# A change to a kernel

A Trainium2 kernel in raw Bass. Each change is traced through the code before it is run; then its result is given, and at the end why.

## The inputs

From the reference program:

~~~python
kernel_name = 'mk_gps_d2_gnn_r8_309ef2'
~~~

The reference program's inputs, by name, type and shape:

~~~text
x: float32 [1250, 1024]
src: int32 [20000]
dst: int32 [20000]
edge_type_2: int32 [20000]
L0_gnn_W: float32 [1024, 1024]
L0_gnn_b: float32 [1024]
L0_mix_W_qkv: float32 [1024, 3072]
L0_mix_gamma: float32 [1024]
L0_mix_beta: float32 [1024]
L0_mix_W_out: float32 [1024, 1024]
L0_mix_b_out: float32 [1024]
L0_ffn_w_gate: int32 [384, 1024]
L0_ffn_w_up: int32 [384, 1024]
L0_ffn_w_down: int32 [1024, 384]
L1_gnn_ln_weight: float32 [1024]
L1_gnn_W_rel: float32 [2, 1024, 286]
L1_gnn_W_root: float32 [1024, 286]
L1_gnn_conv_bias: float32 [286]
L1_gnn_wo_weight: float32 [286, 1024]
L1_mix_w_qkv: float32 [3072, 1024]
L1_mix_w_out: float32 [1024, 1024]
L1_mix_b_out: float32 [1024]
L1_ffn_Wg: float32 [1024, 8]
L1_ffn_W1: float32 [8, 1024, 256]
L1_ffn_b1: float32 [8, 256]
L1_ffn_W2: float32 [8, 256, 1024]
L1_ffn_b2: float32 [8, 1024]
~~~

## The kernel

This version passes the check below. Parts that the changes do not touch are left out, as marked.

~~~python
from contextlib import ExitStack
import numpy as np
import concourse.bass as bass
from concourse import mybir
F32 = mybir.dt.float32
F16 = mybir.dt.float16
I16 = mybir.dt.int16
I32 = mybir.dt.int32
U32 = mybir.dt.uint32
ALU = mybir.AluOpType
ACT = mybir.ActivationFunctionType
AX = mybir.AxisListType
NODES, DIM, EDGES = 1250, 1024, 20000
TN, NT = 128, 10
NP = TN * NT
LAST = NODES - TN * (NT - 1)
KD = DIM // 128
HEADS, DH = 16, 64
PAIRS = HEADS // 2
CH = ((0, 512), (512, 512), (1024, NODES - 1024))
# ... lines 21 to 24 left out
NE, HE = 8, 256
SROWS, SS, BS = 96, 2.0**8, 2.0**4
EP, ET = 125, EDGES // 125
ST = 512
NB = NT * NREL
# ... lines 30 to 33 left out
XS, WS, QS, VS, OS0 = 2.0**10, 2.0**8, 2.0**3, 2.0**6, 2.0**6
PS = QS * QS * DH**0.5
OS1, GS, AS, HS, YS = 2.0**4, 2.0**6, 2.0**6, 2.0**4, 2.0**4
SLOTS = [("mix0_qkv", 3 * PAIRS // 2), ("gnn0", 4), ("mix0_out", 4), ("ffn_up", 3), ("ffn_down", 1),
         ("gnn1", 3), ("gnn1_out", 1), ("mix1_qkv", PAIRS), ("mix1_out", 4), ("moe", 2 * NE)]
ATT = 6 + 6 * NT
TILES = [("mix0", PAIRS * ATT + PAIRS // 2 * NT), ("gnn0", 4 * NT), ("mix0_out", 4 * NT), ("agg0", 2 * NT), ("ffn_up", 18),
         ("ffn_down", 2 * NT), ("gnn1", 5 * NT), ("gnn1_out", 2 * NT), ("mix1", PAIRS * 18),
         ("mix1_out", 4 * NT), ("gate", 30), ("moe", 26 * NE - 6)]
TURNS = [("ln0", NT), ("lnO", NT), ("agg0", 2 * NT), ("ln1", NT), ("ln2", NT), ("gnn1", NT), ("tO", NT), ("ln3", NT)]
def firsts(table):
    at, out = 0, {}
    for name, n in table:
        out[name] = at
# ... lines 48 to 54 stand in the diff
        self.eng, self.sem, self.base, self.local, self.reg, self.per = eng, sem, 0, 0, None, 0
    def value(self):
        v = self.base + self.local
        return v if self.reg is None else self.reg * self.per + v
    def link(self, ins):
        ins.then_inc(self.sem, 1)
        self.local += 1
        self.eng.wait_ge(self.sem, self.value())
# ... lines 63 to 70 left out
def build_program(nc, A, out):
    with ExitStack() as ctx:
# ... lines 73 to 90 left out
        SCR, S1 = 40960, 10240
        R0 = region("R0", SCR + 10240)
        R2 = region("R2", 40960)
        R1 = region("R1", 40960)
        WR = region("WR", 12288 + 4 * 6144)
        SR = region("SR", S1 + 29000)
        XTh, XTl = R0(0, F16, KD, NP), R0(20480, F16, KD, NP)
        OT0h, OT0l = R2(0, F16, KD, NP), R2(20480, F16, KD, NP)
        X = R1(0, F32, NT, DIM, parts=TN)
        O0 = X
        O1 = R2(0, F32, NT, DIM, parts=TN)
# ... lines 102 to 140 left out
        ATh = [SR(S1 + 10240 + 5120 * s, F16, NT, TN, parts=TN) for s in range(2)]
        ATl = [SR(S1 + 12800 + 5120 * s, F16, NT, TN, parts=TN) for s in range(2)]
        HTh, HTl = R2(0, F16, 3, NP), R2(7680, F16, 3, NP)
        sg = [R2(15360 + 2048 * s, F32, 512) for s in range(2)]
        hf = [R2(19456 + 2048 * s, F32, 512) for s in range(2)]
        Hh = [SR(S1, F16, NT, FFP, parts=TN), SR(S1 + 11520, F16, NT, FFP, parts=TN)]
        Hl = [SR(S1 + 5760, F16, NT, FFP, parts=TN), R0(SCR, F16, NT, FFP, parts=TN)]
        y = SR(S1 + 17280, F32, NT, FFP, parts=TN)
        Bi = [R2(15360 * s, I16, NT, 2 * TN, parts=TN) for s in range(2)]
        Bh = [R2(15360 * s + 5120, F16, NT, 2 * TN, parts=TN) for s in range(2)]
        Bl = [R2(15360 * s + 10240, F16, NT, 2 * TN, parts=TN) for s in range(2)]
        ye = R2(0, F32, NT, FFP, parts=TN)
        yTh, yTl = R2(12032, F16, 3, NP), R2(19712, F16, 3, NP)
        cbias = R2(30720, F32, FF, parts=TN)
        qf = [SR(S1 + 5120 * s, F32, NP) for s in range(2)]
# ... lines 156 to 175 stand in the diff
        mv = sb("mv", [TN, NT, 2], F32)
        rstd = sb("rstd", [TN, NT], F32)
        veps = sb("veps", [TN, NT], F32)
        halves = sb("halves", [TN, NT], F32)
        negm = sb("negm", [TN, NT], F32)
        units = sb("units", [128, 4], F32)
        tick = sb("tick", [TN, 2], F32)
# ... lines 183 to 206 left out
        evac = sem("evac")
# ... lines 208 to 216 left out
        z_ready = sem("z_ready")
        turn_done = sem("turn_done")
        turn_hi = sem("turn_hi")
        turn_lo = sem("turn_lo")
# ... lines 221 to 234 left out
        x_biased = sem("x_biased")
# ... lines 236 to 256 left out
        b1_ready, b2_clear, b2_loaded, b2_split = sem("b1_ready"), sem("b2_clear"), sem("b2_loaded"), sem("b2_split")
# ... lines 258 to 260 left out
        def load(eng, n, dst, src):
            if not isinstance(n, int) or n > 0:
                eng.wait_ge(w_split, n)
            eng.dma_start(dst, src).then_inc(w_loaded, 16)
# ... lines 265 to 278 left out
        def piped(make, copy, eng, chain=None, per=0):
            make(0, 0)
            with eng.Fori(0, NT // 2 - 1) as j:
                if chain:
                    chain.enter(j, per)
                for s in range(2):
                    make(j * 2 + (s + 1), 1 - s)
                    copy(j * 2 + s, s)
            if chain:
                chain.leave(NT // 2 - 1)
            make(NT - 1, 1)
            copy(NT - 2, 0)
            copy(NT - 1, 1)
        NORM0 = {"ln0": 0, "lnO": NT, "ln1": 2 * NT, "ln2": 3 * NT, "ln3": 4 * NT}
        def norm_stats(ch, i, tile):
            s = i % 2
            nc.vector.bn_stats(stats[:, s, 0], tile[:, 0:512])
            ch.link(nc.vector.bn_stats(stats[:, s, 1], tile[:, 512:1024]))
            ch.add(nc.vector.tensor_copy(tick[:, 1:2], tick[:, 0:1]))
            nc.vector.bn_aggr(mv[:, i], stats[:, s].rearrange("p a b -> p (a b)")).then_inc(mv_ready, 1)
        def norm_scale(pool, ch, stage, i):
            pool.wait_ge(mv_ready, NORM0[stage] + i + 1)
            at = slice(i, i + 1)
            ch.add(nc.gpsimd.tensor_tensor(negm[:, at], mv[:, i, 0:1], units[0:TN, 0:1], ALU.mult))
            ch.link(nc.gpsimd.tensor_tensor(veps[:, at], mv[:, i, 1:2], units[0:TN, 1:2], ALU.add))
            ch.link(nc.gpsimd.tensor_tensor(rstd[:, at], veps[:, at], halves[:, 0:1], ALU.pow))
            nc.gpsimd.tensor_tensor(nbias[:, at], negm[:, at], rstd[:, at], ALU.mult).then_inc(st_ready, 1)
        def turn_lows(dve, stage, i, s, hi, lo, scale):
            dve.wait_ge(turn_hi, i + (H0[stage] + 1))
            nc.vector.scalar_tensor_tensor(nodes_of(lo, i), turn_view(s), scale, nodes_of(hi, i),
                                           ALU.mult, ALU.subtract).then_inc(turn_lo, 1)
        def norm_dve(dve, ch, stage, hi, lo, scale, src=X):
            for i in range(NT + 1):
                if i < NT:
                    norm_stats(ch, i, src[:, i])
                if i >= 1:
                    turn_lows(dve, stage, i - 1, (i - 1) % 2, hi, lo, scale)
        def norm_one(act, stage, i, src=X, signal=None):
            act.wait_ge(st_ready, NORM0[stage] + i + 1)
            nc.scalar.activation(z[i % 2][:, 0:DIM], src[:, i], ACT.Identity, bias=nbias[:, i:i + 1],
                                 scale=rstd[:, i:i + 1]).then_inc(signal or z_ready, 1)
        def copy_one(act, stage, i, hi, scale):
            act.wait_ge(turn_done, TURN0[stage] + i + 1)
            nc.scalar.activation(nodes_of(hi, i), turn_view(i % 2), ACT.Copy, scale=scale).then_inc(turn_hi, 1)
        def norm_act(act, stage, hi, scale, src=X):
# ... lines 324 to 342 stand in the diff
                for s in range(2):
                    pe.wait_ge(z_ready, j * 2 + (Z0[stage] + s + 1))
                    pe.wait_ge(turn_lo, j * 2 + (r0 + s - 1))
                    turn8(s)
            for i in range(6, NT):
                pe.wait_ge(z_ready, Z0[stage] + i + 1)
                pe.wait_ge(turn_lo, r0 + i - 1)
                turn8(i % 2)
# ... lines 351 to 360 stand in the diff
                pe.wait_ge(evac, T - 3)
        def three(o, terms):
            n, first = len(terms), None
            for k, (ah, al, bh, bl) in enumerate(terms):
                m = nc.tensor.matmul(o, ah, bh, start=(k == 0), stop=False)
                first = first or m
# ... lines 367 to 369 left out
        def gemm_nodes(pe, n, T, b, s, xh, xl, nk, width, chunks, kparts=None, tiles=range(NT)):
            pe.wait_ge(w_split, n + 1)
            kp = kparts or [128] * nk
            Wh, Wl = (w[s][:, 0:nk * width * chunks].rearrange("p (k n) -> p k n", k=nk) for w in (wh, wl))
            for i in tiles:
                for c in range(chunks):
                    t = i * chunks + c
                    wait_ring(pe, T + t)
                    cols, at = slice(c * width, (c + 1) * width), slice(i * TN, (i + 1) * TN)
                    x, m = three(ps[0:TN, (b + t) % 4, 0:width],
                                 [(xh[0:kp[k], k, at], xl[0:kp[k], k, at], Wh[0:kp[k], k, cols], Wl[0:kp[k], k, cols])
                                  for k in range(nk)])
                    if t == 0:
                        x.then_inc(slot_begun, 1)
                    m.then_inc(mm_done, 1)
        def unit(pe, n, t, o, xh, xl, i):
            pe.wait_ge(w_split, n + 1)
            Wh, Wl = (w[n % 2][:, 0:2048].rearrange("p (k n) -> p k n", k=KD) for w in (wh, wl))
            at = slice(i * TN, (i + 1) * TN)
            x, m = three(o, [(xh[:, k, at], xl[:, k, at], Wh[:, k], Wl[:, k]) for k in range(KD)])
            if t % NT == 0:
                x.then_inc(slot_begun, 1)
            m.then_inc(mm_done, 1)
        def g_unit(pe, u):
            T = TILE0["gnn0"] + u
            wait_ring(pe, T)
# ... lines 396 to 406 stand in the diff
        def out_loop(eng, stage, tile_stage, body):
            n0, T0 = SLOT0[stage], TILE0[tile_stage]
            with eng.Fori(0, 2) as j:
                for s in range(2):
                    body(j * 2 + (n0 + s), j * (2 * NT) + (T0 + s * NT), (T0 + s * NT) % 4, s, j * 2 + s)
        def add_to_x(dve, T, b, i, cols, scale):
            dve.wait_ge(mm_done, T + 1)
            x = X[:, i, cols]
            nc.vector.scalar_tensor_tensor(x, ps[0:TN, b % 4, 0:x.shape[1]], scale, x,
                                           ALU.mult, ALU.add).then_inc(evac, 1)
# ... lines 417 to 424 left out
        def v0_pe(pe, d, T):
            n = SLOT0["mix0_qkv"] + 3 * d
            pe.wait_ge(w_split, n + 1)
            W = [w[n % 2][:, 0:2048].rearrange("p (k n) -> p k n", k=KD) for w in (wh, wl)]
            for i in range(NT):
                wait_ring(pe, T + i)
                at = slice(i * TN, (i + 1) * TN)
# ... lines 432 to 436 left out
        def v0_act(act, d, T):
            if d >= 2:
                act.wait_ge(p_used, (d - 1) * 120)
            for i in range(NT):
                act.wait_ge(mm_done, T + i + 1)
                nc.scalar.activation(Vst[d % 2][:, i, :, 0:DH],
                                     ps[0:TN, (T + i) % 4, 0:256].rearrange("p (h d) -> p h d", h=4), ACT.Copy,
                                     scale=VS / (XS * WS)).then_inc(hi_done, 1)
        def v0_dve(dve, d, T):
            for i in range(NT):
                dve.wait_ge(hi_done, T + i + 1)
                nc.vector.scalar_tensor_tensor(
                    Vst[d % 2][:, i, :, DH:128], ps[0:TN, (T + i) % 4, 0:256].rearrange("p (h d) -> p h d", h=4),
                    VS / (XS * WS), Vst[d % 2][:, i, :, 0:DH], ALU.mult, ALU.subtract).then_inc(evac, 1)
        def qk0_pe(pe, p, T):
            n = SLOT0["mix0_qkv"] + 3 * (p // 2) + 1 + p % 2
            pe.wait_ge(w_split, n + 1)
            W = [w[n % 2][:, 0:2048].rearrange("p (k j n) -> p k j n", k=KD, j=2) for w in (wh, wl)]
# ... lines 455 to 463 left out
        def qk0_act(act, p, T):
            for j in range(2):
                for c, (off, w) in enumerate(CH):
# ... lines 467 to 470 left out
                    nc.scalar.activation(scr[2 * j][:, off:off + w], ps[:, (T + t) % 4, 0:w], ACT.Copy,
                                         scale=QS / (XS * WS)).then_inc(hi_done, 1)
        def qk0_dve(dve, p, T):
            for j in range(2):
                for c, (off, w) in enumerate(CH):
                    t = 3 * j + c
                    dve.wait_ge(hi_done, T + (t + 1))
                    nc.vector.scalar_tensor_tensor(scr[2 * j + 1][:, off:off + w], ps[:, (T + t) % 4, 0:w],
                                                   QS / (XS * WS), scr[2 * j][:, off:off + w],
                                                   ALU.mult, ALU.subtract).then_inc(evac, 1)
# ... lines 481 to 494 left out
        def attn_pe(pe, p, T, s):
            units = [(g, kb) for g in range(6) for kb in range(NT)]
            V, v0 = values_of(p)
            def score(u):
                g, kb = units[u]
                h, c = GROUPS[g]
                off, w = CH[c]
# ... lines 502 to 510 left out
            for u in range(60):
# ... lines 512 to 515 left out
                off, w = CH[c]
# ... lines 517 to 537 left out
        def attn_act(act, p, T, s):
            for u in range(60):
                g, kb = divmod(u, NT)
                h, c = GROUPS[g]
                off, w = CH[c]
# ... lines 543 to 554 left out
        def acc_act(act, p, g):
            h, c = GROUPS[g]
            off, w = CH[c]
# ... lines 558 to 562 left out
        def fold_act(act, p, h):
            act.wait_ge(fold_done, p * 2 + (h + 1))
            nc.scalar.activation(
                O0[:, :, bass.ds(p * 128 + h * DH, DH)].rearrange("p (a b) d -> p a b d", a=2),
                pt[0:TN, 1, :, 0:5 * DH].rearrange("p a (b d) -> p a b d", d=DH), ACT.Copy).then_inc(fold_out, 1)
        def attn_dve(dve, p, T, s):
            for u in range(6 * NT):
                w, r = CH[GROUPS[u // NT][1]][1], rows_of(u % NT)
                dve.wait_ge(hi_done, T + (u + 1))
                nc.vector.scalar_tensor_tensor(Pl[u % 4][0:r, 0:w], ps[0:r, (T + u) % 4, 0:w], 0.0, Ph[u % 4][0:r, 0:w],
                                               ALU.max, ALU.subtract).then_inc(evac, 1)
# ... lines 574 to 587 left out
        def pairs1(eng, first, second, chain=None, per=0):
            T0 = TILE0["mix1"]
# ... lines 590 to 605 left out
        def experts(eng, up, down):
# ... lines 607 to 610 left out
            e, T = NE - 2, MT1 + 26 * (NE - 2)
# ... lines 612 to 614 left out
        def up_slot(e):
            return SLOT0["moe"] if isinstance(e, int) and e == 0 else e * 2 + (SLOT0["moe"] - 1)
        def moe_up_pe(pe, e, T, s, b=None):
            b = T if b is None else b
            pe.wait_ge(w_split, up_slot(e) + 1)
            par = 0 if isinstance(e, int) and e == 0 else 1
            W = [w[par][:, 0:2048].rearrange("p (k n) -> p k n", k=KD) for w in (wh, wl)]
# ... lines 622 to 628 stand in the diff
            n = e * 2 + (SLOT0["moe"] + 2) if not lastone else SLOT0["moe"] + 2 * NE - 1
            gemm_nodes(pe, n, T, b, 1 if lastone else 0, MHh[s], MHl[s], 2, 512, 2)
        def soft_tiles(soft, p, T, b, s):
            for t in range(13):
                if t < 3:
                    w = CH[t][1]
                    view = lambda a, w=w: a[:, 0:w]
# ... lines 636 to 640 left out
        def _(pe):
            pe.wait_ge(const_ready, 1)
            for i in range(NT):
                pe.wait_ge(z_ready, i + 1)
                if i >= 2:
                    pe.wait_ge(turn_lo, i - 1)
                turn8(i % 2)
            pe.wait_ge(e_total, 1)
            pe.wait_ge(turn_lo, NT)
# ... lines 650 to 653 left out
            r0 = TURN0["lnO"]
            for i in range(NT):
                for u in range(max(2, 4 * i), 4 * i + 4):
                    g_unit(pe, u)
                pe.wait_ge(z_ready, Z0["lnO"] + i + 1)
                pe.wait_ge(turn_lo, r0 + i - 1)
                turn8(i % 2)
            T0 = TILE0["mix0_out"]
            pe.wait_ge(turn_lo, r0 + NT)
            pe.wait_ge(evac, T0)
            for st in range(NST):
# ... lines 665 to 673 left out
                if st in OUTS_AT:
                    u = OUTS_AT.index(st)
                    if u >= 2:
                        pe.wait_ge(evac, T0 + u - 1)
                    unit(pe, SLOT0["mix0_out"] + u // NT, u, out_bank(u), OT0h, OT0l, u % NT)
            T0, r0 = TILE0["agg0"], TURN0["agg0"]
            pe.wait_ge(b_free, NST)
            def turn(i, s):
                pe.wait_ge(z_ready, i + (Z0["agg0"] + 1))
                for a in range(2):
                    pe.wait_ge(turn_lo, i * 2 + (r0 + a - 1))
# ... lines 685 to 689 left out
            def gather(i, s):
                pe.wait_ge(at_lo, i + 1)
                pe.wait_ge(g_back, 16)
                for c in range(2):
                    wait_ring(pe, i * 2 + (T0 + c))
# ... lines 695 to 720 left out
            n0, T0, r0 = SLOT0["gnn1"], TILE0["gnn1"], TURN0["ln2"]
# ... lines 722 to 724 left out
            def turn2(i):
                pe.wait_ge(z_ready, Z0["ln2"] + i + 1)
                pe.wait_ge(turn_lo, r0 + i - 1)
                turn8(i % 2)
            def root(i):
                pe.wait_ge(turn_lo, r0 + i + 1)
# ... lines 731 to 744 left out
            with pe.Fori(0, NT // 2) as q:
                for r in range(NREL):
                    pe.wait_ge(c_lo, q * 2 + (r + 1))
                    for l in range(2):
                        t = 3 * NT + 2 * r + l
                        wait_ring(pe, q * 4 + (T0 + t))
                        at = slice(l * TN, (l + 1) * TN)
# ... lines 752 to 756 left out
            r0 = TURN0["gnn1"]
            for i in range(NT):
                pe.wait_ge(turn_lo, r0 + i - 1)
                for k in range(3):
                    t = nc.tensor.transpose(pt[:, i % 2, 0, k * TN:(k + 1) * TN],
                                            y[:, i, YOFF[k]:YOFF[k] + 128], ident[0:TN, 0:TN])
                t.then_inc(turn_done, 1)
            pe.wait_ge(turn_lo, r0 + NT)
            n = SLOT0["gnn1_out"]
            gemm_nodes(pe, n, TILE0["gnn1_out"], TILE0["gnn1_out"], n % 2, yTh, yTl, 3, 512, 2)
            T0 = TILE0["mix1"]
# ... lines 768 to 774 stand in the diff
                    _, m = three(ps[0:TN, (b + 3 + i) % 4, 0:256],
                                 [(XTh[:, k, at], XTl[:, k, at], W[0][:, k, 128:384], W[1][:, k, 128:384])
                                  for k in range(KD)])
                    m.then_inc(mm_done, 1)
            def attend1(p, T, b, s):
                pe.wait_ge(k_done, p * 13 + 13)
                for i in range(NT):
# ... lines 782 to 785 left out
                for a in range(5):
                    wait_ring(pe, T + a)
                    for l in range(2):
                        i = 2 * a + l
                        m = nc.tensor.matmul(ps[0:TN, (b + a) % 4, l * 130:(l + 1) * 130],
                                             qf[s][:, i * TN:(i + 1) * TN], kvs[:, s], start=True, stop=True)
# ... lines 792 to 809 stand in the diff
            for a in range(3):
                t = TILE0["gate"] + 7 + a
                wait_ring(pe, t)
                for l in range(4 if a < 2 else 2):
                    m = nc.tensor.matmul(ps[0:SROWS, t % 4, l * TN:(l + 1) * TN], gsx[:, 4 * a + l],
                                         ident_h, start=True, stop=True)
                m.then_inc(mm_done, 1)
            pe.wait_ge(evac, TILE0["gate"] + 10)
            pe.wait_ge(b2_split, 1)
            for i in range(NT):
                for c in range(2):
                    t = TILE0["gate"] + 10 + 2 * i + c
                    wait_ring(pe, t)
                    nc.tensor.matmul(ps[0:TN, t % 4, :], scT[:, i * TN:(i + 1) * TN],
                                     b2s[:, c * 512:(c + 1) * 512], start=True, stop=True).then_inc(mm_done, 1)
            experts(pe, moe_up_pe, moe_down_pe)
        @block.scalar
        def _(act):
            for i in range(-1, NT):
                if i + 1 < NT:
# ... lines 830 to 833 left out
                    nc.scalar.activation(z[s][:, 0:DIM], xt(i + 1), ACT.Identity, bias=nbias[:, i + 1:i + 2],
                                         scale=rstd[:, i + 1:i + 2]).then_inc(z_ready, 1)
                if i >= 0:
                    act.wait_ge(turn_done, i + 1)
                    nc.scalar.activation(nodes_of(XTh, i), turn_view(i % 2), ACT.Copy, scale=XS).then_inc(turn_hi, 1)
            mix0(act, v0_act, qk0_act, attn_act)
            r0 = TURN0["lnO"]
            def norm(i):
                norm_one(act, "lnO", i, O0, z_normed)
            def g_high(u):
# ... lines 844 to 846 left out
                nc.scalar.activation(gstage[u % 4][:, 0], gtmp[u % 2], ACT.Copy, scale=GS).then_inc(g_hi, 1)
            for i in range(2):
                norm(i)
            for i in range(NT):
                for u in range(4 * i, 4 * i + 4):
                    g_high(u)
                act.wait_ge(turn_done, r0 + i + 1)
                nc.scalar.activation(nodes_of(OT0h, i), turn_view(i % 2), ACT.Copy, scale=OS0).then_inc(turn_hi, 1)
# ... lines 855 to 858 left out
            for st in range(NST):
# ... lines 860 to 862 left out
                nc.scalar.activation(rw[st % 2], pb[st % 2][0:TN, 0:BW], ACT.Copy).then_inc(rows_out, 1)
            T0, r0 = TILE0["agg0"], TURN0["agg0"]
            with act.Fori(0, NT // 2) as j:
                for s in range(2):
                    i = j * 2 + s
                    act.wait_ge(t_ready, i + 1)
                    act.wait_ge(mm_done, i * 2 + (T0 - 2))
                    nc.scalar.activation(ATh[s], t32, ACT.Copy).then_inc(at_hi, 1)
            act.wait_ge(bc_saved, 16)
            norm_act(act, "ln1", XTh, XS)
            for u in range(9):
# ... lines 874 to 878 left out
                nc.scalar.activation(sg[u % 2][:, 0:w], ps[:, T % 4, 0:w], ACT.Silu,
                                     scale=1.0 / (127.0 * XS)).then_inc(sg_ready, 1)
            for i in range(NT):
# ... lines 882 to 885 left out
                act.wait_ge(z_ready, Z0["ln2"] + i + 1)
# ... lines 887 to 890 left out
            T0 = TILE0["gnn1"] + NT
# ... lines 892 to 900 left out
            with act.Fori(0, NT // 2) as q:
                for r in range(NREL):
                    act.wait_ge(c_loaded[r], q * 16 + 16)
                    act.wait_ge(mm_done, q * 4 + (TILE0["gnn1"] + 3 * NT + 2 * r - 2))
                    nc.scalar.activation(Bh[r], Bi[r], ACT.Copy).then_inc(c_hi, 1)
            act.wait_ge(y_min, 1)
            nc.scalar.activation(ye, ye, ACT.Exp).then_inc(y_exp, 1)
            r0 = TURN0["gnn1"]
            for i in range(NT):
                act.wait_ge(turn_done, r0 + i + 1)
                nc.scalar.activation(yTh[:, :, i * TN:(i + 1) * TN], turn_view(i % 2, 3), ACT.Copy,
                                     scale=YS).then_inc(turn_hi, 1)
            def soft(T, b, E, s, view):
                e = s
                act.wait_ge(mm_done, T + 1)
                if not isinstance(E, int) or E >= 2:
                    act.wait_ge(k_done, E - 1)
                nc.scalar.activation(view(er[e]), view(ps[:, b % 4, :]), ACT.Relu,
                                     scale=1.0 / (XS * WS)).then_inc(e_relu, 1)
                act.wait_ge(evac, T + 1)
# ... lines 921 to 928 stand in the diff
                                                 else b1t[:, :, e:e + 1]).rearrange("p h a -> p (h a)"),
                                     ACT.Copy).then_inc(b1_ready, 1)
                act.wait_ge(b1_ready, e + 1)
                for h in range(2):
                    for c, (off, w) in enumerate(CH):
                        t = 3 * h + c
                        act.wait_ge(mm_done, T + (t + 1))
                        nc.scalar.activation(MHh[s][:, h, off:off + w], ps[:, (b + t) % 4, 0:w], ACT.Relu,
                                             bias=b1s[:, s, h:h + 1],
                                             scale=1.0 / (XS * WS)).then_inc(m_hi, 1)
            act.wait_ge(g_mask, 1)
            nc.scalar.activation(gs[2], gs[1], ACT.Exp).then_inc(g_exp, 1)
# ... lines 941 to 944 left out
        def _(pool):
# ... lines 946 to 970 left out
            def split_begin(n, width, scale):
                if not isinstance(n, int) or n >= 2:
                    pool.wait_ge(slot_begun, n)
                if scale == 1.0:
                    pool.wait_ge(w_float, n - SLOT0["ffn_up"] + 1)
                else:
                    pool.wait_ge(w_loaded, 16 * n + 16)
# ... lines 978 to 980 left out
            def split_scale(width):
                w = wst[:, 0:width]
                ch.link(g.tensor_tensor(w, w, units[:, 2:3].to_broadcast([128, width]), ALU.mult))
            def split_high(s, width):
                ch.link(g.tensor_tensor(wh[s][:, 0:width], wst[:, 0:width],
                                        units[:, 3:4].to_broadcast([128, width]), ALU.mult))
            def split_low(s, width):
                g.tensor_tensor(wl[s][:, 0:width], wst[:, 0:width], wh[s][:, 0:width], ALU.subtract).then_inc(w_split, 1)
            def split(n, s, width, scale=WS):
                split_begin(n, width, scale)
                if width == KD * FF:
                    split_gain(width)
                if scale != 1.0:
                    split_scale(width)
                split_high(s, width)
                split_low(s, width)
            def split_loop(n0, count, width):
                with pool.Fori(0, count // 2) as j:
                    ch.enter(j, 4)
                    for s in range(2):
                        split(j * 2 + (n0 + s), (n0 + s) % 2, width)
                ch.leave(count // 2)
            def norm_pool(stage):
                for i in range(NT):
                    norm_scale(pool, ch, stage, i)
            def add_bias(n, bias):
                pool.wait_ge(b_loaded, 16 * n)
                for i in range(NT):
                    if n == 3:
                        pool.wait_ge(xr_loaded[i], 16)
                    g.tensor_tensor(X[:, i], X[:, i], bias, ALU.add).then_inc(x_biased, 1)
# ... lines 1012 to 1044 left out
            pool.wait_ge(z_ready, Z0["lnO"] + NT)
# ... lines 1046 to 1052 left out
            with pool.Fori(0, NT // 2) as j:
                for s in range(2):
                    pool.wait_ge(at_hi, j * 2 + (s + 1))
                    g.tensor_tensor(ATl[s], t32, ATh[s], ALU.subtract).then_inc(at_lo, 1)
# ... lines 1057 to 1060 left out
            def residual(i):
                pool.wait_ge(z_ready, Z0["ln2"] + i + 1)
                g.tensor_tensor(X[:, i], X[:, i], z[i % 2][:, 0:DIM], ALU.add).then_inc(zx_added, 1)
            pool.wait_ge(lnw_loaded, 16)
            for i in range(NT + 1):
# ... lines 1066 to 1071 left out
                if i == 3:
                    split_scale(KD * FF)
                if i == 5:
                    split_high(0, KD * FF)
                if i == 7:
                    split_low(0, KD * FF)
                if i >= 1:
                    residual(i - 1)
            pool.wait_ge(ms_ready, 1)
            g.tensor_tensor(ssq[:, :], ssq[:, :], halves[:, :], ALU.pow).then_inc(ms_root, 1)
            split(25, 1, KD * FF)
            split(26, 0, KD * FF)
            split(27, 1, 3072)
            split_loop(28, 8, 3072)
            split(36, 0, 2048)
# ... lines 1087 to 1094 stand in the diff
                sp.dma_start(ei[:, j], A[n].rearrange("(p t) -> p t", p=EP)).then_inc(e_loaded, 16)
            sp.dma_start(lnw[:, :], A["ln_weight"]).then_inc(lnw_loaded, 16)
            def x_rows(i):
                return A["x"][i * TN:i * TN + rows_of(i)]
            for i in range(NT):
                if i >= 2:
                    sp.wait_ge(z_ready, i - 1)
# ... lines 1102 to 1117 left out
            for j, n in enumerate(("L0_mix_gamma", "L0_mix_beta")):
                sp.dma_start(bcast[j], A[n].unsqueeze(0).to_broadcast([TN, DIM])).then_inc(b_loaded, 16)
            load(sp, 13, wst[:, 0:2048], A["w_gnn0"][1])
            sp.wait_ge(e_moved, 16 * ET)
            sp.dma_start(bias_g, A["L0_gnn_b"].unsqueeze(0).to_broadcast([TN, DIM])).then_inc(gb_loaded, 16)
            sp.wait_ge(b_loaded, 32)
            sp.dma_start(bias_o, A["L0_mix_b_out"].unsqueeze(0).to_broadcast([TN, DIM])).then_inc(b_loaded, 16)
            sp.wait_ge(fold_out, HEADS)
            sp.dma_start(es, edges_d.rearrange("(t p q) c -> p t q c", p=128, q=4)).then_inc(e_back, 16)
            for i in range(NT):
# ... lines 1128 to 1135 left out
                sp.wait_ge(turn_done, TURN0["lnO"] + i + 1)
                sp.dma_start(X[0:rows_of(i), i], x_rows(i)).then_inc(xr_loaded[i], 16)
# ... lines 1138 to 1140 left out
            sp.wait_ge(mm_done, TILE0["agg0"])
# ... lines 1142 to 1155 left out
            sp.wait_ge(w_split, SLOT0["gnn1_out"])
# ... lines 1157 to 1168 left out
            sp.wait_ge(evac, TILE0["mix1_out"])
            sp.dma_start(bcast[1], A["L1_mix_b_out"].unsqueeze(0).to_broadcast([TN, DIM])).then_inc(b_loaded, 16)
            for n in (37, 38, 39):
                load(sp, n, wst[:, 0:2048], A["w_out1"][n - SLOT0["mix1_out"]])
            sp.wait_ge(turn_done, TURN0["tO"] + NT)
            sp.dma_start(b1t, A["b1"]).then_inc(gate_w, 16)
            sp.wait_ge(b2_clear, 1)
            for r in range(0, SROWS, 32):
                sp.dma_start(b2r[r:r + NE], A["L1_ffn_b2"]).then_inc(b2_loaded, 16)
            sp.dma_start(wg_f, A["L1_ffn_Wg"].rearrange("(k p) e -> p k e", p=128)).then_inc(gate_w, 16)
            sp.dma_start(gid, A["rev"].unsqueeze(0).to_broadcast([TN, NE])).then_inc(gate_w, 16)
            with sp.Fori(0, 2 * NE) as i:
                load(sp, i + SLOT0["moe"], wst[:, 0:2048], one(A["w_moe"][bass.ds(i, 1)]))
            for i in range(NT):
                sp.wait_ge(evac, MT1 + 26 * (NE - 1) + 2 * i + 2)
                sp.dma_start(out[i * TN:i * TN + rows_of(i)], X[0:rows_of(i), i]).then_inc(stored, 16)
            sp.wait_ge(stored, 16 * NT)
        @block.vector
        def _(dve):
            v = nc.vector
            ch = Chain(dve, dve_chain)
            def stt(o, a, scalar, b, op0, op1):
                return v.scalar_tensor_tensor(o, a, scalar, b, op0, op1)
# ... lines 1192 to 1217 left out
            v.tensor_tensor(small[:, 0, 1:NB], small[:, 1, 1:NB], small[:, 1, 0:NB - 1],
                            ALU.subtract).then_inc(e_total, 1)
# ... lines 1220 to 1241 left out
            T0 = TILE0["gnn0"]
# ... lines 1243 to 1249 left out
            def g_low(u):
                dve.wait_ge(evac, T0 + u + 1)
                dve.wait_ge(g_hi, u + 1)
                stt(gstage[u % 4][:, 1], gtmp[u % 2], GS, gstage[u % 4][:, 0], ALU.mult,
                    ALU.subtract).then_inc(g_ready, 1)
# ... lines 1255 to 1258 left out
            for i in range(NT):
                dve.wait_ge(z_gained, i + 1)
                zz = z[i % 2][:, 0:DIM]
                v.tensor_tensor(zz, zz, bcast[1], ALU.add).then_inc(z_ready, 1)
# ... lines 1263 to 1285 left out
            def add_rows(st):
                off = dve.value_load(st_offi[0:1, st:st + 1], min_val=0, max_val=(NB - 1) * NP)
# ... lines 1288 to 1297 left out
            for st in range(NST):
                if st + 2 < NST:
                    hot(st + 2)
                if st in OUTS_AT:
# ... lines 1302 to 1306 left out
                    stt(x, out_bank(u), 1.0 / (OS0 * WS), x, ALU.mult, ALU.add).then_inc(evac, 1)
# ... lines 1308 to 1315 left out
            T0, r0 = TILE0["agg0"], TURN0["agg0"]
            def make(i, s):
                dve.wait_ge(turn_done, i * 2 + (r0 - 2))
                v.tensor_tensor(z[s], row(Bc, i * 2), row(Bc, i * 2 + 1), ALU.add).then_inc(z_ready, 1)
                dve.wait_ge(turn_done, i * 2 + (r0 + 1))
                if not (isinstance(i, int) and i == 0):
                    dve.wait_ge(at_lo, i)
                v.tensor_tensor(t32[:, 0:KD].rearrange("p (b k) n -> p b k n", b=2), turn_view(0, parts=TN),
                                deg[:, 1, 0:KD].rearrange("p (b k) -> p b k", b=2).unsqueeze(3)
                                .to_broadcast([TN, 2, 4, TN]), ALU.mult).then_inc(turn_lo, 1)
                dve.wait_ge(turn_done, i * 2 + (r0 + 2))
                v.tensor_tensor(t32[:, KD:NT], turn_view(1, 2, parts=TN),
                                deg[:, 1, KD:NT].unsqueeze(2).to_broadcast([TN, 2, TN]),
                                ALU.mult).then_inc(turn_lo, 1)
                dve.wait_ge(turn_lo, i * 2 + (r0 + 2))
                d = row(t32, i)
                stt(d, ident[0:TN, 0:TN], deg[:, 1, bass.ds(i, 1)], d, ALU.mult, ALU.add).then_inc(t_ready, 1)
# ... lines 1333 to 1349 left out
            for u in range(9):
# ... lines 1351 to 1362 left out
                v.tensor_tensor(HTl[:, u // 3, off:off + w], h, hh, ALU.subtract).then_inc(h_done, 1)
# ... lines 1364 to 1375 left out
            v.tensor_scalar(ssq[:, :], ssq[:, :], 1.0 / DIM, 1e-6, ALU.mult, ALU.add).then_inc(ms_ready, 1)
            dve.wait_ge(ms_root, 1)
            ch.link(v.tensor_scalar(rn[:, 0], ssq[:, :], 1.0 / (XS * WS), None, ALU.mult))
            v.tensor_scalar(rn[:, 1], ssq[:, :], HS / (XS * WS), None, ALU.mult).then_inc(rn_ready, 1)
# ... lines 1380 to 1384 left out
            T0 = TILE0["gnn1"]
# ... lines 1386 to 1390 left out
            for r in range(NREL):
                for i in range(NT):
                    T = T0 + (r + 1) * NT + i
                    dve.wait_ge(h_hi, r * NT + i + 1)
                    stt(Hl[r][:, i, 0:FF], ps[0:TN, T % 4, 0:FF], rn[:, 1, i:i + 1], Hh[r][:, i, 0:FF],
                        ALU.mult, ALU.subtract).then_inc(evac, 1)
            dve.wait_ge(evac, T0 + 3 * NT)
            v.engine_nop().then_inc(h_done, 2 * NT)
            def low(u, r):
                dve.wait_ge(c_hi, u + 1)
                v.tensor_tensor(Bl[r], Bi[r], Bh[r], ALU.subtract).then_inc(c_lo, 1)
            def mean_add(q, r, c0):
                for l in range(2):
# ... lines 1404 to 1411 left out
                    stt(yy, o[:, 0:FF], dens[:, 1:2], yy, ALU.mult, ALU.add).then_inc(evac, 1)
# ... lines 1413 to 1423 left out
            dve.wait_ge(evac, T0 + 5 * NT)
# ... lines 1425 to 1427 left out
            stt(y, ye, -1.0, y, ALU.add, ALU.add).then_inc(y_done, 1)
            for i in range(NT):
                dve.wait_ge(turn_hi, H0["gnn1"] + i + 1)
                at = slice(i * TN, (i + 1) * TN)
                stt(yTl[:, :, at], turn_view(i % 2, 3), YS, yTh[:, :, at], ALU.mult,
                    ALU.subtract).then_inc(turn_lo, 1)
# ... lines 1434 to 1441 left out
            def first1(p, T, b, s):
                for t in range(13):
# ... lines 1444 to 1446 left out
                    if t < 3:
                        off, w = CH[t]
# ... lines 1449 to 1459 left out
            def second1(p, T, b, s):
                dve.wait_ge(kv_done, p + 1)
                kv = pt[:, 0, s]
                for h in range(2):
                    rows = slice(h * DH, (h + 1) * DH)
# ... lines 1465 to 1467 left out
                for a in range(5):
                    dve.wait_ge(mm_done, T + (a + 1))
                    dve.wait_ge(evac, T + a)
                    o = ps[0:TN, (b + a) % 4, 0:260].rearrange("p (l n) -> p l n", l=2)
                    dd = dens[:, :].rearrange("p (l h) -> p l h", l=2)
                    ch.link(v.tensor_scalar(dd, o[:, :, 128:130], 1e-6, None, ALU.add))
                    ch.link(v.reciprocal(dens[:, :], dens[:, :]))
                    v.tensor_tensor(O1[:, 2 * a:2 * a + 2, bass.ds(p * 128, 128)]
                                    .rearrange("p l (h d) -> p l h d", h=2),
# ... lines 1477 to 1500 stand in the diff
            for half in (*MHh, *MHl):
                ch.link(v.memset(half[:, :, NODES:NP], 0.0))
            T = TILE0["gate"]
            def wide(a):
                return a.unsqueeze(2).to_broadcast([TN, NT, NE])
            revs = gid.unsqueeze(1).to_broadcast([TN, NT, NE])
            dve.wait_ge(mm_done, T + 1)
            v.tensor_scalar(gs[0], ps[0:TN, T % 4, 0:NT * NE].rearrange("p (i e) -> p i e", e=NE),
                            1.0 / (XS * WS), None, ALU.mult).then_inc(evac, 1)
            dve.wait_ge(evac, T + 1)
            ch.link(v.tensor_reduce(g1[0], gs[0], AX.X, ALU.max))
            v.tensor_tensor(gs[1], gs[0], wide(g1[0]), ALU.subtract).then_inc(g_mask, 1)
            dve.wait_ge(g_exp, 1)
            ch.link(v.tensor_reduce(g1[1], gs[2], AX.X, ALU.add))
# ... lines 1515 to 1533 left out
            v.tensor_scalar(gs[6], gs[5], 1.0 / WS, None, ALU.mult).then_inc(scores_ready, 1)
            dve.wait_ge(scores_ready, 1)
            def up(eng, e, T, s, b=None):
                b = T if b is None else b
                for h in range(2):
                    for c, (off, w) in enumerate(CH):
# ... lines 1540 to 1545 left out
                        stt(MHl[s][:, h, off:off + w], m, 0.0, MHh[s][:, h, off:off + w],
                            ALU.max, ALU.subtract).then_inc(m_done, 1)
# ... lines 1548 to 1557 left out
            for a in range(3):
                t, w = TILE0["gate"] + 7 + a, (512, 512, 256)[a]
                dve.wait_ge(mm_done, t + 1)
                v.tensor_copy(scT[:, 512 * a:512 * a + w], ps[0:SROWS, t % 4, 0:w]).then_inc(evac, 1)
# ... lines 1562 to 1567 left out
def lay_out(inputs):
# ... lines 1569 to 1586 left out
    gate, up = (kp(np.asarray(inputs[n]).T).reshape(128, KD, 3, 128) for n in ("L0_ffn_w_gate", "L0_ffn_w_up"))
# ... lines 1588 to 1619 left out
~~~

## The check

Each version is built for the chip and then run in the instruction-level simulator with its race detector on. The run must end, and the outputs must be finite and agree with the reference within bounds. A version can fail by a data race, a semaphore race, a deadlock, NaN or inf, wrong values, a read of memory that it has not written, or a refusal by the build. The simulator fills memory that was never written with NaN and refuses most reads of bytes that still belong to an earlier tile.

## Change 1, to the kernel above

~~~diff
--- before.py
+++ after.py
@@ -48,7 +48,7 @@
         at += n
     return out
 SLOT0, TILE0, TURN0 = firsts(SLOTS), firsts(TILES), firsts(TURNS)
-Z0 = firsts([(n, NT) for n in ("ln0", "lnO", "agg0", "ln1", "ln2", "tO", "ln3")])
+Z0 = firsts([(n, NT) for n in ("ln0", "lnO", "agg0", "ln1", "ln2", "ln3")])
 H0 = firsts([(n, NT) for n in ("ln0", "lnO", "ln1", "ln2", "gnn1", "tO", "ln3")])
 class Chain:
     def __init__(self, eng, sem):
@@ -156,20 +156,21 @@
         kf = [SR(S1 + 10240 + 5120 * s, F32, NT, 128, parts=TN) for s in range(2)]
         vf = [SR(S1 + 20480, F32, NT, 129, parts=TN), R0(SCR, F32, NT, 129, parts=TN)]
         er = [SR(2048 * j, F32, 512) for j in range(4)]
-        MHh = [R2(10240 * s, F16, 2, NP) for s in range(2)]
-        MHl = [R2(10240 * s + 5120, F16, 2, NP) for s in range(2)]
-        mr = [R2(20480 + 2048 * s, F32, 512) for s in range(2)]
-        b1t = R2(24576, F32, 2, NE)
-        b2r = R2(24640, F32, DIM, parts=SROWS)
-        scT = R2(28736, F16, NP, parts=SROWS)
-        b2s = R2(31296, F16, DIM, parts=SROWS)
-        gsx = R2(37120, F16, NT, SROWS, parts=TN)
-        ident_h = R2(39040, F16, 128)
-        wg_f = R2(33856, F32, KD, NE)
-        wg_h, wg_l = R2(34112, F16, KD, NE), R2(34240, F16, KD, NE)
-        gs = [R2(34368 + 320 * j, F32, NT, NE, parts=TN) for j in range(8)]
-        g1 = [R2(36928 + 40 * j, F32, NT, parts=TN) for j in range(4)]
-        gid = R2(37088, F32, NE, parts=TN)
+        XMh, XMl = R2(0, F16, KD, NP), R2(20480, F16, KD, NP)
+        MHh = [R0(10240 * s, F16, 2, NP) for s in range(2)]
+        MHl = [R0(10240 * s + 5120, F16, 2, NP) for s in range(2)]
+        mr = [R0(20480 + 2048 * s, F32, 512) for s in range(2)]
+        b1t = SR(S1, F32, 2, NE)
+        b2r = SR(S1 + 64, F32, DIM, parts=SROWS)
+        scT = SR(S1 + 4160, F16, NP, parts=SROWS)
+        b2s = SR(S1 + 6720, F16, DIM, parts=SROWS)
+        wg_f = SR(S1 + 8768, F32, KD, NE)
+        wg_h, wg_l = SR(S1 + 9024, F16, KD, NE), SR(S1 + 9152, F16, KD, NE)
+        gs = [SR(S1 + 9280 + 320 * j, F32, NT, NE, parts=TN) for j in range(8)]
+        g1 = [SR(S1 + 11840 + 40 * j, F32, NT, parts=TN) for j in range(4)]
+        gid = SR(S1 + 12000, F32, NE, parts=TN)
+        gsx = SR(S1 + 12032, F16, NT, SROWS, parts=TN)
+        ident_h = SR(S1 + 13952, F16, 128)
         ident = sb("ident", [128, 128], F32)
         fold = sb("fold", [128, DH], F32)
         stats = sb("stats", [TN, 2, 2, 6], F32)
@@ -324,19 +325,9 @@
             for i in range(NT):
                 if i >= 2:
                     copy_one(act, stage, i - 2, hi, scale)
-                if stage in NORM0:
-                    norm_one(act, stage, i, src)
-                else:
-                    nc.scalar.activation(z[i % 2][:, 0:DIM], src[:, i], ACT.Copy).then_inc(z_ready, 1)
+                norm_one(act, stage, i, src)
             for i in (NT - 2, NT - 1):
                 copy_one(act, stage, i, hi, scale)
-        def turn_pe(pe, stage):
-            r0 = TURN0[stage]
-            with pe.Fori(0, NT // 2) as j:
-                for s in range(2):
-                    pe.wait_ge(z_ready, j * 2 + (Z0[stage] + s + 1))
-                    pe.wait_ge(turn_lo, j * 2 + (r0 + s - 1))
-                    turn8(s)
         def turn_ahead(pe, stage, product):
             r0 = TURN0[stage]
             with pe.Fori(0, 3) as j:
@@ -351,10 +342,10 @@
                 product([i - 6])
             pe.wait_ge(turn_lo, r0 + NT)
             product(range(4, NT))
-        def turn8(s):
+        def turn8(s, src=None):
             for k in range(KD):
                 t = nc.tensor.transpose(pt[:, s, k // 4, k % 4 * TN:(k % 4 + 1) * TN],
-                                        z[s][:, k * 128:(k + 1) * 128], ident[0:TN, 0:TN])
+                                        (z[s] if src is None else src)[:, k * 128:(k + 1) * 128], ident[0:TN, 0:TN])
             t.then_inc(turn_done, 1)
         def wait_ring(pe, T):
             if not isinstance(T, int) or T >= 4:
@@ -396,11 +387,11 @@
             unit(pe, SLOT0["gnn0"] + u // NT, u, ps[0:TN, T % 4, 0:256], XTh, XTl, u % NT)
         def out_bank(u):
             return ps[0:TN, 3, 0:256] if u % 2 == 0 else pt[0:TN, 1, 1, 0:256]
-        def gemm_features(pe, T, b, Wh, Wl, begin=False):
+        def gemm_features(pe, T, b, Wh, Wl, xh, xl, begin=False):
             for c, (off, w) in enumerate(CH):
                 wait_ring(pe, T + c)
                 x, m = three(ps[:, (b + c) % 4, 0:w],
-                             [(Wh(k), Wl(k), XTh[:, k, off:off + w], XTl[:, k, off:off + w]) for k in range(KD)])
+                             [(Wh(k), Wl(k), xh[:, k, off:off + w], xl[:, k, off:off + w]) for k in range(KD)])
                 if begin and c == 0:
                     x.then_inc(slot_begun, 1)
                 m.then_inc(mm_done, 1)
@@ -622,7 +613,7 @@
             for h in range(2):
                 cols = slice(h * 128, (h + 1) * 128)
                 gemm_features(pe, T + 3 * h, b + 3 * h, lambda k: W[0][:, k, cols], lambda k: W[1][:, k, cols],
-                              begin=(h == 0))
+                              XMh, XMl, begin=(h == 0))
         def moe_down_pe(pe, e, T, s, b):
             pe.wait_ge(m_done, e * 6 + 6)
             lastone = isinstance(e, int) and e == NE - 1
@@ -768,7 +759,8 @@
             def qkv1(p, T, b, s):
                 pe.wait_ge(w_split, p + (SLOT0["mix1_qkv"] + 1))
                 W = [w[s].rearrange("p (k n) -> p k n", k=KD) for w in (wh, wl)]
-                gemm_features(pe, T, b, lambda k: W[0][:, k, 0:128], lambda k: W[1][:, k, 0:128], begin=True)
+                gemm_features(pe, T, b, lambda k: W[0][:, k, 0:128], lambda k: W[1][:, k, 0:128],
+                              XTh, XTl, begin=True)
                 for i in range(NT):
                     wait_ring(pe, T + (3 + i))
                     at = slice(i * TN, (i + 1) * TN)
@@ -792,18 +784,40 @@
                     m.then_inc(mm_done, 1)
             pairs1(pe, qkv1, attend1)
             T0 = TILE0["mix1_out"]
-            turn_ahead(pe, "tO", lambda tiles: gemm_nodes(pe, SLOT0["mix1_out"], T0, T0, 0, XTh, XTl, KD, 256, 1, tiles=tiles))
-            for i in range(1, 4):
-                gemm_nodes(pe, SLOT0["mix1_out"] + i, T0 + NT * i, T0 + NT * i, i % 2, XTh, XTl, KD, 256, 1)
-            turn_pe(pe, "ln3")
-            pe.wait_ge(turn_lo, TURN0["ln3"] + NT)
+            n0, r0, r3 = SLOT0["mix1_out"], TURN0["tO"], TURN0["ln3"]
+            def turnO(i):
+                pe.wait_ge(turn_lo, r0 + i - 1)
+                turn8(i % 2, O1[:, i])
+            def out1(c, i):
+                gemm_nodes(pe, n0 + c, T0 + NT * c, T0 + NT * c, c % 2, XTh, XTl, KD, 256, 1, tiles=[i])
+            def turn3(i):
+                pe.wait_ge(z_ready, Z0["ln3"] + i + 1)
+                pe.wait_ge(turn_lo, r3 + i - 1)
+                turn8(i % 2)
+            pe.wait_ge(evac, T0)
+            for i in range(3):
+                turnO(i)
+            for i in range(NT):
+                if i + 3 < NT:
+                    turnO(i + 3)
+                pe.wait_ge(turn_lo, r0 + i + 1)
+                out1(0, i)
+            for c in (1, 2):
+                for i in range(NT):
+                    out1(c, i)
+            for i in range(NT + 3):
+                if i < NT:
+                    out1(3, i)
+                if i >= 3:
+                    turn3(i - 3)
+            pe.wait_ge(turn_lo, r3 + NT)
             T = TILE0["gate"]
             pe.wait_ge(gate_split, 1)
             wait_ring(pe, T)
             for i in range(NT):
                 at = slice(i * TN, (i + 1) * TN)
                 _, m = three(ps[0:TN, T % 4, i * NE:(i + 1) * NE],
-                             [(XTh[:, k, at], XTl[:, k, at], wg_h[:, k], wg_l[:, k]) for k in range(KD)])
+                             [(XMh[:, k, at], XMl[:, k, at], wg_h[:, k], wg_l[:, k]) for k in range(KD)])
             m.then_inc(mm_done, 1)
             moe_up_pe(pe, 0, MT0, 0)
             pe.wait_ge(scores_ready, 1)
@@ -921,8 +935,9 @@
                 nc.scalar.activation(view(er[2 + e]), view(er[2 + e]), ACT.Exp).then_inc(e_exp, 1)
             pairs1(act, lambda p, T, b, s: soft_tiles(soft, p, T, b, s), lambda p, T, b, s: None)
             act.wait_ge(evac, TILE0["mix1_out"])
-            norm_act(act, "tO", XTh, OS1, src=O1)
-            norm_act(act, "ln3", XTh, XS)
+            for i in range(NT):
+                copy_one(act, "tO", i, XTh, OS1)
+            norm_act(act, "ln3", XMh, XS)
             def up(eng, e, T, s, b=None):
                 b = T if b is None else b
                 nc.scalar.activation(b1s[:, s], (b1t[:, :, bass.ds(e, 1)] if not isinstance(e, int)
@@ -1087,8 +1102,18 @@
             add_bias(4, bcast[1])
             for n in (37, 38, 39):
                 split(n, n % 2, 2048)
-            norm_pool("ln3")
-            split_loop(40, 16, 2048)
+            for i in range(NT):
+                norm_scale(pool, ch, "ln3", i)
+                if i == 0:
+                    split_begin(40, 2048, WS)
+                if i == 2:
+                    split_scale(2048)
+                if i == 4:
+                    split_high(0, 2048)
+                if i == 6:
+                    split_low(0, 2048)
+            split(41, 1, 2048)
+            split_loop(42, 14, 2048)
         @block.sync
         def _(sp):
             for j, n in enumerate(("src", "dst", "edge_type_2")):
@@ -1477,24 +1502,34 @@
                                     o[:, :, 0:128].rearrange("p l (h d) -> p l h d", h=2),
                                     dd.unsqueeze(3).to_broadcast([TN, 2, 2, DH]), ALU.mult).then_inc(evac, 1)
             pairs1(dve, first1, second1, ch, 20)
-            piped(lambda i, s: None, lambda i, s: turn_lows(dve, "tO", i, s, XTh, XTl, OS1), dve)
-            for i in range(4):
+            def out1(i, k):
+                if i == 0:
+                    dve.wait_ge(x_biased, NT + k + 1)
+                T = TILE0["mix1_out"] + NT * i + k
+                add_to_x(dve, T, T, k, slice(i * 256, (i + 1) * 256), 1.0 / (OS1 * WS))
+            for k in range(NT + 3):
+                if k < NT:
+                    turn_lows(dve, "tO", k, k % 2, XTh, XTl, OS1)
+                if k >= 3:
+                    out1(0, k - 3)
+            v.memset(b2r, 0.0).then_inc(b2_clear, 1)
+            ch.link(v.memset(gsx, 0.0))
+            ch.link(v.tensor_copy(ident_h, ident[:, :]))
+            for i in (1, 2):
                 for k in range(NT):
-                    if i == 0:
-                        dve.wait_ge(x_biased, NT + k + 1)
-                    T = TILE0["mix1_out"] + NT * i + k
-                    add_to_x(dve, T, T, k, slice(i * 256, (i + 1) * 256), 1.0 / (OS1 * WS))
-                if i == 0:
-                    v.memset(b2r, 0.0).then_inc(b2_clear, 1)
-                    ch.link(v.memset(gsx, 0.0))
-                    ch.link(v.tensor_copy(ident_h, ident[:, :]))
-                if i == 2:
-                    dve.wait_ge(b2_loaded, 48)
-                    ch.link(v.tensor_scalar(b2s, b2r, BS, None, ALU.mult))
-                    stt(b2s[64:64 + NE], b2r[64:64 + NE], BS, b2s[64:64 + NE], ALU.mult,
-                        ALU.subtract).then_inc(b2_split, 1)
-            dve.wait_ge(evac, TILE0["gate"])
-            norm_dve(dve, ch, "ln3", XTh, XTl, XS)
+                    out1(i, k)
+            dve.wait_ge(b2_loaded, 48)
+            ch.link(v.tensor_scalar(b2s, b2r, BS, None, ALU.mult))
+            stt(b2s[64:64 + NE], b2r[64:64 + NE], BS, b2s[64:64 + NE], ALU.mult,
+                ALU.subtract).then_inc(b2_split, 1)
+            for k in range(NT):
+                out1(3, k)
+                dve.wait_ge(evac, TILE0["mix1_out"] + 3 * NT + k + 1)
+                norm_stats(ch, k, X[:, k])
+                if k >= 4:
+                    turn_lows(dve, "ln3", k - 4, k % 2, XMh, XMl, XS)
+            for k in range(NT - 4, NT):
+                turn_lows(dve, "ln3", k, k % 2, XMh, XMl, XS)
             dve.wait_ge(gate_w, 48)
             ch.link(v.tensor_scalar(wg_h, wg_f, WS, None, ALU.mult))
             stt(wg_l, wg_f, WS, wg_h, ALU.mult, ALU.subtract).then_inc(gate_split, 1)
~~~

### Trace

1. Hunks in order.
 - `Z0` loses "tO".
 - Layout: `XMh`, `XMl` are new in R2. `MHh`, `MHl`, `mr` go to R0. The gate and bias buffers go to SR from S1.
 - `norm_act` always normalises; `turn_pe` is removed.
 - `turn8` gains `src`; `gemm_features` gains `xh, xl`.
 - PE interleaves O1 turns, out1 tiles and ln3 turns.
 - ACT runs only `copy_one` for "tO", then ln3 into `XMh`.
 - Pool mixes `split(40)` into ln3.
 - DVE interleaves lows, adds and stats.

2. Space. `XMh` is 8*1280*2 = 20480 bytes, so the pair fills R2's 40960 exactly. `MHh`/`MHl` take R0 bytes 0..20480 and `mr` ends at 24576, below SCR. In SR, relative to S1: b1t 0..64, b2r ..4160, scT ..6720, b2s ..8768, wg_f ..9024, wg_h/wg_l ..9280, gs ..11840, g1 ..12000, gid ..12032, gsx ..13952, ident_h ..14208. No two overlap, and SR holds 29000 past S1.

3. Old contents of SR. Those bytes held `qf` and `kf[0]`. Could PE still be reading them at `v.memset(b2r, 0.0)`? DVE has already waited on mm_done for out1(0, 9), which PE issues after every attend1 matmul; matmuls complete in program order according to the Trainium skill's TensorE page. The SP write of `b1t` waits `turn_done` at tO+NT, and PE began turnO only after `evac` T0. `er` ends at 8192, below S1. Closed.

4. Old contents of R2. `O1` fills R2 and PE now transposes it directly. `XMh` is first written by ACT's `copy_one("ln3", 0)`, after `turn_done` r3+1. That count includes all ten turnO, so the reads are over. `XMl` follows `turn_hi`. O1's writes are DVE's in second1, and `pe.wait_ge(evac, T0)` precedes the first turn. O1 is F32 over TN partitions, as `z` was. Closed.

5. Old contents of R0. `XTh`/`XTl` are read by out1 up to (3, 9). DVE clears `half[:, :, NODES:NP]` after its mm_done wait for that tile, and after ACT's copies through turn_hi. ACT's `MHh` writes wait for later MoE tiles. The gate and `moe_up_pe` now read `XMh`/`XMl`, so MH writes do not disturb them.

6. First PE phase, r0 = TURN0["tO"]. turnO(0) and (1) need turn_lo r0-1 and r0; turnO(2) needs r0+1, given by DVE k=0. At i=0: turnO(3) needs r0+2, so DVE k=1. out1(0,0) needs r0+1. At i=5: turnO(8) needs lows 0..6; DVE reaches k=6 after out1(0,2), which PE issued at i=2. wait_ring for tile 5 needs tile 1 evacuated, at DVE k=4. At i=9: low 9, DVE k=9, after out1(0,5). The DVE tail k=10..12 adds tiles 7..9. No cycle. The slot of turn i is free since lows through i-2 are done.

7. Does `tiles=[i]` break the slot count? In `gemm_nodes` t = i, so `slot_begun` rises only for i=0, once per slot; bank is (T+t)%4 and `out1` on DVE uses `T0 + NT*i + k`. They agree.

8. Weights and SP. load(39) needs w_split 39, so slot 38 split, so slot_begun 38, so out1(1,0). That needs no b2 load. SP then waits turn_done and `b2_clear`, both produced before DVE's `b2_loaded` wait. The three loads (r=0,32,64) give 48. PE out1(3,·) needs split 39, which needs slot 38 begun. DVE's pause at `b2_loaded` can hold PE, first at turn3(0)'s `z_ready` wait. Closed.

9. Last PE phase, r3 = TURN0["ln3"]. DVE k: out1(3,k), own evac T0+31+k, stats k, low k-4. PE i: out1(3,i), turn3(i-3). Trip k=4: low 0 needs turn3(0), issued at PE i=3; its z needs stats 0. Trip i=5: turn3(2) needs turn_lo r3+1, low 0, at DVE k=4, which needs out1(3,4), earlier on PE. Ring at i=5 needs tile 1. Trip i=9: turn3(6) needs low 4 at k=8. Tail: turn3(9) at i=12 needs low 7; DVE's last loop does 6, 7, then 8, 9. Parity: k and k-4 match, so `k % 2` names the right slot.

10. Stats. `norm_stats` reads X[:, k] after the evac wait for that tile's add, so the same-engine read-after-write carries a semaphore. mv_ready goes up once per tile in order, matching NORM0["ln3"]+i+1. ACT reads X[:, i] after st_ready; later writes to X on DVE come after turn_hi of ln3.

11. z. Removing tO leaves ln3 as the sixth `Z0` entry, and only `norm_one` increments then. ln3's norm(i) for i>=2 follows `copy_one(i-2)`, hence turn3(i-2). norm(0) and norm(1) follow st_ready, long after the ln2 readers; ACT also waits `evac` at mix1_out. The placement of z is left out, but the printed SR names at S1 start above the 10240 bytes below it.

12. Pool. At i=0 `split_begin(40)` needs slot_begun 40 (out1(3,0) begun, already implied by stats 0) and w_loaded 656. SP's load 40 waits w_split 40, which split 39 gave. wh[0] was last read by slot 38, finished before slot 39's recorded matmul. Scale, high, low sit after norms 2, 4, 6, each linked. split(41) needs slot 40 begun, moe up 0, and ln3 is finished on Pool by then. `split_loop(42, 14)` covers 42..55; four links per trip match `ch.enter(j, 4)`.

13. PSUM. ACT's copy and DVE's low on one pt slot are ordered by turn_hi; PE refills that slot only after turn_lo. The kv reads in pt precede evac T0, which PE awaits. Gate bank T%4 has wait_ring. Callers of `turn_pe` or `gemm_features` in the left-out lines cannot be checked; every printed call is updated.

14. Weighing. The riskiest new access is ACT's ln3 copy into `XMh` on top of O1; turn_done beyond r3 closes it. The MH buffers over XT close by mm_done. No wait cycle appears in the interleaving. The forecast is that the version passes.

Verdict before the run: it passes the check (chance of passing: 85 in 100).

### Result

The version passed the check.

## Why change 1 passed

A near version deadlocked:

~~~text
DeadlockException: Deadlock detected!
simulate(): machine quiescent with 54 timeline(s) still parked — deadlock:
  core 0 I-12751: parked on SemWait { wait: SyncWait { sync_type: semaphore, id: 106, ant_name: Some("evac"), wait_mode: sem_ge_imm, wait_value: Some(921), wait_reg: None }, receive_overhead_ns: 29 }
  core 0 I-12768: 
~~~

From that version to this one:

~~~diff
--- before.py
+++ after.py
@@ -1503,26 +1503,30 @@
                                     dd.unsqueeze(3).to_broadcast([TN, 2, 2, DH]), ALU.mult).then_inc(evac, 1)
             pairs1(dve, first1, second1, ch, 20)
-            for i in range(NT):
-                turn_lows(dve, "tO", i, i % 2, XTh, XTl, OS1)
-            for i in range(4):
+            def out1(i, k):
+                if i == 0:
+                    dve.wait_ge(x_biased, NT + k + 1)
+                T = TILE0["mix1_out"] + NT * i + k
+                add_to_x(dve, T, T, k, slice(i * 256, (i + 1) * 256), 1.0 / (OS1 * WS))
+            for k in range(NT + 3):
+                if k < NT:
+                    turn_lows(dve, "tO", k, k % 2, XTh, XTl, OS1)
+                if k >= 3:
+                    out1(0, k - 3)
+            v.memset(b2r, 0.0).then_inc(b2_clear, 1)
+            ch.link(v.memset(gsx, 0.0))
+            ch.link(v.tensor_copy(ident_h, ident[:, :]))
+            for i in (1, 2):
                 for k in range(NT):
-                    if i == 0:
-                        dve.wait_ge(x_biased, NT + k + 1)
-                    T = TILE0["mix1_out"] + NT * i + k
-                    add_to_x(dve, T, T, k, slice(i * 256, (i + 1) * 256), 1.0 / (OS1 * WS))
-                    if i == 3:
-                        dve.wait_ge(evac, T + 1)
-                        norm_stats(ch, k, X[:, k])
-                        if k >= 4:
-                            turn_lows(dve, "ln3", k - 4, k % 2, XMh, XMl, XS)
-                if i == 0:
-                    v.memset(b2r, 0.0).then_inc(b2_clear, 1)
-                    ch.link(v.memset(gsx, 0.0))
-                    ch.link(v.tensor_copy(ident_h, ident[:, :]))
-                if i == 2:
-                    dve.wait_ge(b2_loaded, 48)
-                    ch.link(v.tensor_scalar(b2s, b2r, BS, None, ALU.mult))
-                    stt(b2s[64:64 + NE], b2r[64:64 + NE], BS, b2s[64:64 + NE], ALU.mult,
-                        ALU.subtract).then_inc(b2_split, 1)
+                    out1(i, k)
+            dve.wait_ge(b2_loaded, 48)
+            ch.link(v.tensor_scalar(b2s, b2r, BS, None, ALU.mult))
+            stt(b2s[64:64 + NE], b2r[64:64 + NE], BS, b2s[64:64 + NE], ALU.mult,
+                ALU.subtract).then_inc(b2_split, 1)
+            for k in range(NT):
+                out1(3, k)
+                dve.wait_ge(evac, TILE0["mix1_out"] + 3 * NT + k + 1)
+                norm_stats(ch, k, X[:, k])
+                if k >= 4:
+                    turn_lows(dve, "ln3", k - 4, k % 2, XMh, XMl, XS)
             for k in range(NT - 4, NT):
                 turn_lows(dve, "ln3", k, k % 2, XMh, XMl, XS)
~~~

The easiest place to break is the first interleave. On PE, trip i issues `turnO(i + 3)` and then `out1(0, i)`. From i=4, `wait_ring` (`pe.wait_ge(evac, T - 3)`) makes tile i wait until tile i-4 has been evacuated.

The entries of `TILES` before "mix1_out" sum to 920. At i=4, T is 924, so PE waits for evac 921: tile 0's `add_to_x`. That is the wait in the message.

The near version's DVE ran all ten `turn_lows` first. By then PE had issued turns 0 to 7. `turn_lows` 8 needs `turn_hi`, which needs `turnO(8)`, which PE issues only at i=5. DVE's tile 0 add stood behind `turn_lows` 8 and 9, so neither queue could move. What the second id in the message waits for is cut off; that DVE stands at its `turn_hi` wait is likely.

Here `if k >= 3: out1(0, k - 3)` puts tile 0's add at k=3, needing only PE's i=0. At k=8, DVE has already done adds 0 to 4, so PE is past i=4 and turn 8 is issued.

The earlier kernel also ran all lows first. It was safe because `turn_ahead` issued only `product([i - 6])` for i=6 to 9, four tiles for four banks, before `product(range(4, NT))`.

The four ring slots come from the code; that matmuls complete in program order and that the Vector queue is strict FIFO is what the Trainium skill's PSUM page states.

The trace in hindsight. One detail in step 12 is false: of scale, high and low only the first two are linked, since `split_low` ends in `.then_inc(w_split, 1)` without `ch.link`; its own count of four links per trip needs exactly that, and the verdict does not rest on it. Step 6 decided it: it set the ring wait against the order of lows and adds on DVE, giving low 6 after `out1(0,2)` and tile 1's add at k=4. Those recount correctly. It did not run trip i=4, the exact stall of the near version, but its i=5 trip tests the same relation. Step 9 did the same for ln3, where low 4 comes at k=8.

Step 11's placement of `z` and step 13's kv reads in `pt` and unseen callers rested on left-out lines. The simulator pass settles these doubts for the simulator; a chip was not run.

To carry over. When one engine's transposes and products are interleaved over a four-slot ring, check that the evacuating engine reaches each product's add before any later transpose result that the producer issues only after its ring wait.
